# A change to a kernel

A Trainium2 kernel in raw Bass. Each change is traced through the code before it is run; then its result is given, and at the end why.

## The inputs

From the reference program:

~~~python
kernel_name = 'mk_conv_preact_d4_conv_nhwc32_db3b4f'
~~~

The reference program's inputs, by name, type and shape:

~~~text
x: float32 [16, 224, 224, 32]
L0_conv_W: float32 [32, 2]
L0_conv_b: float32 [2]
L1_conv_W: float32 [4, 3, 3, 32, 32]
L1_conv_b: float32 [4, 32]
L2_conv_R_real: float32 [32, 32, 32, 32]
L2_conv_R_imag: float32 [32, 32, 32, 32]
L2_conv_W: float32 [32, 32]
L2_conv_b: float32 [32]
L3_conv_R_real: float32 [32, 32, 32, 32]
L3_conv_R_imag: float32 [32, 32, 32, 32]
L3_conv_W: float32 [32, 32]
L3_conv_b: float32 [32]
~~~

## The kernel

This version passes the check below. Parts that the changes do not touch are left out, as marked.

~~~python
import concourse.bass as bass
from concourse import mybir
from contextlib import ExitStack
import numpy as np
f32 = mybir.dt.float32
bf16 = mybir.dt.bfloat16
i32 = mybir.dt.int32
ALU = mybir.AluOpType
ACT = mybir.ActivationFunctionType
AX = mybir.AxisListType
SIZE = 224
C = 32
P = 128
HR = SIZE // 2
QG = P // C
NBLK = SIZE // QG
BANK = 512
MODES = 32
KP = 2 * MODES
# ... lines 20 to 26 left out
def constants():
    r = np.arange(SIZE, dtype=np.float64)
    n = np.arange(MODES, dtype=np.float64)
    root = np.sqrt(1.0 / SIZE)
# ... lines 31 to 50 left out
    rows = np.zeros((QG, 32, 2, KP))
# ... lines 52 to 56 left out
    cols = np.zeros((2, 2, 32, 4, 2, MODES))
    for pair in range(4):
        for side in range(2 if pair < 3 else 1):
# ... lines 60 to 66 left out
    out = {
        "k_fwdr": fwdr.reshape(64, 4, KP), "k_dctj": dctj, "k_dcti": np.tile(dct, (4, 1)),
# ... lines 69 to 100 left out
def shift_conv_forward(nc, NB, x, w1, b1, w0, b0, con, statm, xpad, x2s, spec):
    ctx = ExitStack()
    with Semaphores(nc) as sems, ctx:
        def sb(name, shape, dt=f32):
            return ctx.enter_context(nc.sbuf_tensor("A_" + name, shape, dt))
        def sem(name):
            return sems.new("A_" + name)
        CHQ = 28
        TILES = 16
        UNITS = 14
# ... lines 111 to 114 left out
        OUTS = 2
        PIECES = (0, 4, 7, 11, 14)
# ... lines 117 to 121 left out
        sign = [sb(f"sign{i}", [P, (rows + 2) * LW], bf16) for i, rows in enumerate((16, 12))]
        rin = [sb(f"rin{i}", [P, CHQ * C]) for i in range(RING)]
        moved = sb("moved", [P, TN])
# ... lines 125 to 130 stand in the diff
        nx = sb("nx", [P, 1])
        addsum = sb("addsum", [P, TILES])
        convsum = [sb(f"convsum{i}", [P, UNITS]) for i in range(3)]
        convsq = [sb(f"convsq{i}", [P, UNITS]) for i in range(3)]
        mv = sb("mv", [P, 2])
        sm = sb("sm", [P, 32])
# ... lines 137 to 143 left out
        cbias = [sb(f"cbias{i}", [P, 1]) for i in range(3)]
        m1 = sb("m1", [P, 1])
# ... lines 146 to 152 stand in the diff
        zrow = early[0:29, 48 * C:48 * C + BANK]
        wtap = early[:, 64 * C:68 * C].rearrange("p (g c) -> p g c", c=C)
# ... lines 155 to 161 left out
        bias = sb("bias", [P, 1])
        epst = sb("epst", [P, 1])
# ... lines 164 to 170 stand in the diff
        off_ready = sem("off_ready")
        off_seen = sem("off_seen")
# ... lines 173 to 175 left out
        a_full = sem("a_full")
        a_copied = sem("a_copied")
# ... lines 178 to 183 stand in the diff
        rowspec_full = sem("rowspec_full")
        col_read = sem("col_read")
        spec_full = sem("spec_full")
        spec_sb = sem("spec_sb")
        spec_stored = sem("spec_stored")
        stored = [sem(f"stored{i}") for i in range(3)]
        mean_in = sem("mean_in")
        mean_out = sem("mean_out")
        var_in = sem("var_in")
        var_out = sem("var_out")
        nk_ready = sem("nk_ready")
# ... lines 195 to 197 left out
        wload = sem("wload")
        setup = sem("setup")
# ... lines 200 to 213 stand in the diff
            return TILES + 2 * TILES * (b + 1) + at
        def tile_loaded(b, at):
# ... lines 216 to 218 left out
        def junk_place(has_v, has_x):
# ... lines 220 to 233 left out
        def junk_y(b, n):
            if isinstance(b, int) and b >= NB - 2:
                return 4 * TILES + STEADY * (NB - 2) + UNITS * (b - NB + 2) + n
            return 4 * TILES + STEADY * b + PLACE[True, True]["y", n]
        def ring_base(b):
            if isinstance(b, int) and b == 0:
                return 0
            return 36 * b - 8
# ... lines 242 to 250 stand in the diff
        def piece_of(n):
            return [n < last for last in PIECES[1:]].index(True)
        def tile_view(q, k):
            t, ch = divmod(k, 8)
            lo, hi = (0, 16) if t == 0 else (16, 28)
            return lps(q)[:, lo:hi, 2 * CHQ * ch:2 * CHQ * (ch + 1)]
        @block.sync
        def _(sp):
# ... lines 259 to 264 left out
            def load(flat, k, slot):
                rows = flat.rearrange("(l f) c -> l (f c)", l=32)
                for i in range(QG):
                    first = i * SIZE + (k % 8) * CHQ
                    sp.dma_start(rin[slot][32 * i:32 * i + 32, :],
                                 rows[:, first * C:(first + CHQ) * C]).then_inc(in_full[slot], 16)
# ... lines 271 to 277 left out
            def store_spec(b):
                sp.wait_ge(spec_sb, b + 1)
                sp.sem_inc(off_seen, 1)
                plane = spec[bass.ds(b, 1)].rearrange("o p f -> (o p) f")
                planes = plane.rearrange("(g e c) (m y) -> g e m c y", g=4, e=2, m=16)
                for e in range(2):
                    for g in range(4):
                        sp.dma_start(planes[g, e],
                                     specout[64 * e + 16 * g:64 * e + 16 * g + 16, :].rearrange("m (c y) -> m c y", y=MODES)
                                     ).then_inc(spec_stored, 16)
# ... lines 288 to 291 left out
            sp.wait_ge(pad_done, 16 * (SIZE * C // BANK + 1))
            def body(b, has_x, has_tail):
                back = None
                for s in range(SLOTS):
                    for k in x_tiles(s) if has_x else ():
                        sp.wait_ge(tile_turned, tile_no(b, x_at(k)) - RING + 1)
                        sp.sem_inc(off_seen, 1)
                        load_x(b + 2, k, x_at(k) % RING)
                    for k in s_tiles(s):
                        if k == 0:
                            sp.wait_ge(off_ready, b + 2)
                            sp.sem_inc(off_seen, 1)
                            dy = sp.value_load(offi[0:1, 0:1], min_val=0, max_val=MAXOFF)
                            dx = sp.value_load(offi[0:1, 1:2], min_val=0, max_val=MAXOFF)
                            back = dy * SIZE + dx
                            sp.sem_inc(off_taken, 1)
# ... lines 308 to 314 stand in the diff
            with sp.Fori(0, (NB - 4) // 3) as i:
                for k in range(3):
# ... lines 317 to 321 left out
            sp.wait_ge(spec_stored, 8 * 16 * NB)
        @block.tensor
        def _(pe):
            pe.wait_ge(setup, 2)
            nc.tensor.matmul(mps[:, 0:1], wtap[0:C, :, :], mones[0:C, :], start=True, stop=False)
            nc.tensor.matmul(mps[:, 0:1], braw[:, :, :], ones[0:4, 0:1], start=False, stop=True).then_inc(mean_out, 1)
            def ring_item(seq):
                if not isinstance(seq, int) or seq >= 2:
                    pe.wait_ge(a_copied, seq - 1)
            def average(k, mats):
                pe.wait_ge(mean_in, k)
                for out, lhs, rhs in mats:
# ... lines 334 to 340 stand in the diff
                    average(k, [(mps[:, 4:5], con["k_pair"][:], sm[:, 2:3])])
                elif i == 3:
                    average(k, [(mps[:, 6:8], ones[0:C, :], wsc[:])])
                else:
                    average(k, [(mps[:, 8:9], con["k_pair"][:], sm[:, 8:9])])
            def lines(n, s, part, step, tap):
                c = piece_of(n)
# ... lines 348 to 354 stand in the diff
                top, bottom = slice(96, 128), slice(0, 32)
                def whole(s, tap):
                    return nc.tensor.matmul(banks[:, s, 0:LPN], cfull[:, tap, :], lines(n, s, slice(0, P), 0, tap),
# ... lines 358 to 372 left out
                whole(1, 2).then_inc(conv_full, 1)
            def turn_back(b, q, n):
# ... lines 375 to 391 stand in the diff
                    for G in (2 * p, 2 * p + 1):
                        g = G % 4
                        last = nc.tensor.matmul(vps[32 * g:32 * g + 32, :], con["k_dctj"][:, half, :],
                                                tout[G % OUTS][:, half, :], start=(half == 0), stop=(half == 1),
                                                skip_group_check=True)
                last.then_inc(tout_read, 1)
            rs = rowspec[:, :, :].rearrange("p n (r c) -> p (n r) c", c=C)
            def turn_spec(b, k, seq):
                if k == 0:
                    pe.wait_ge(rowspec_full, (b + 1) * NSPEC)
                ring_item(seq)
                pe.sem_inc(pe_seen, 1)
                for j in range(4):
                    last = nc.tensor.transpose(aps[k % 2][0:64, j * P:(j + 1) * P], rs[:, :, 16 * (k % 2) + 4 * (k // 2) + j], con["k_ident"][:])
# ... lines 406 to 440 stand in the diff
                for k in range(3):
                    body(3 * i + 1 + k, (1 + k) % 3, True, True, True, True)
# ... lines 443 to 450 stand in the diff
                n = 16 if k < 8 else 12
                return junk[:, 0:n * 2 * CHQ].rearrange("p (l f) -> p l f", l=n)
            def junk_free(number):
                if not isinstance(number, int) or number > 0:
                    act.wait_ge(junk_done, number)
            def sum_x(b, q, k, tile):
                act.wait_ge(tile_turned, tile + 1)
                junk_free(junk_x(b, ("sum", k)))
                nc.scalar.activation(junk_view(k), tile_view(q, k), ACT.Copy, accum_out=xsum[:, k:k + 1]).then_inc(junk_done, 1)
# ... lines 460 to 472 left out
            def copy_back(b, q, n):
                for half in range(2):
# ... lines 475 to 489 stand in the diff
                act.wait_ge(a_full, seq + 1)
                if k >= 1:
                    act.wait_ge(col_read, b * 7 + k)
                elif not isinstance(b, int) or b > 0:
                    act.wait_ge(spec_full, b)
# ... lines 495 to 501 stand in the diff
                act.wait_ge(conv_added, UNITS * b + n + 1)
# ... lines 503 to 505 left out
            def root(b):
                act.wait_ge(var_in, b + 2)
                nc.scalar.activation(sm[:, 4:5], sm[:, 3:4], ACT.Sqrt, bias=epst[:]).then_inc(var_out, 1)
            def lower(b, q):
                act.wait_ge(fix_ready, b + 2)
                for strip in (image[q][:, 0:4 * LPN], lps(q)[:, 4:28, 0:2 * CHQ]):
                    last = nc.scalar.activation(strip, strip, ACT.Identity, bias=nbias[:])
                last.then_inc(fixed, 1)
            for k in range(TILES):
                x_tile(0, 0, k, k)
            root(-1)
            lower(-1, 0)
            def body(b, q, has_v, has_s, has_x, has_tail):
# ... lines 519 to 543 stand in the diff
                for k in range(3):
# ... lines 545 to 555 left out
        def _(dve):
            at = {"base": 0, "n": 0}
            def link(ins):
                at["n"] += 1
                ins.then_inc(step, 1)
                dve.wait_ge(step, at["base"] + at["n"])
# ... lines 562 to 579 left out
            for i in range(QG):
                rows = slice(32 * i, 32 * i + 32)
# ... lines 582 to 585 left out
            dve.wait_ge(mean_out, 1)
            link(nc.vector.tensor_copy(bias[:], mps[:, 0:1]))
            def guess(b):
                dve.wait_ge(junk_done, junk_x(b, ("sum", 0)) + 1)
                nc.vector.tensor_scalar(nx[:], xsum[:, 0:1], -1.0 / TN, None, ALU.mult).then_inc(nx_ready, 1)
            def statistics(b, i, q):
                if i == 0:
                    dve.wait_ge(junk_done, junk_x(b + 1, ("square", TILES - 1)) + 1)
                    link(nc.vector.tensor_reduce(sm[:, 26:27], xsum[:], AX.X, ALU.add))
# ... lines 595 to 606 stand in the diff
                    link(nc.vector.scalar_tensor_tensor(out=sm[:, 2:3], in0=sm[:, 10:11], scalar=sm[:, 10:11], in1=mv[:, 1:2],
                                                        op0=ALU.mult, op1=ALU.add))
                    dve.sem_inc(mean_in, 1)
# ... lines 610 to 615 stand in the diff
                                                        in1=lin[:, 0:1], op0=ALU.mult, op1=ALU.mult))
                    nc.vector.tensor_scalar(nmean[:], sm[:, 0:1], -1.0, None, ALU.mult)
                    nc.vector.tensor_tensor(nbias[:], sm[:, 0:1], lin[:, 0:1], ALU.mult).then_inc(fix_ready, 1)
                    link(nc.vector.scalar_tensor_tensor(out=sm[:, 11:12], in0=sm[:, 1:2], scalar=sm[:, 0:1],
                                                        in1=lin[:, 0:1], op0=ALU.subtract, op1=ALU.mult))
                    link(nc.vector.tensor_scalar(wsc[:], w0s[:], sm[0:C, 11:12], None, ALU.mult))
                    dve.sem_inc(mean_in, 1)
                if i == 3:
# ... lines 624 to 632 left out
                    dve.sem_inc(off_ready, 1)
# ... lines 634 to 645 left out
            def add_shifted(b, q, k, at_tile):
# ... lines 647 to 656 left out
                lo = 0 if t == 0 else 4
                if ch == 0:
# ... lines 659 to 661 left out
                    if t == 0:
                        link(nc.vector.tensor_tensor(moved[:, 0:8 * CHQ], moved[:, 0:8 * CHQ], rmask[:], ALU.mult))
                elif t == 0:
                    link(nc.vector.scalar_tensor_tensor(out=moved[:, 0:8 * CHQ], in0=moved[:, 0:8 * CHQ], scalar=nmean[:],
                                                        in1=rmask[:], op0=ALU.add, op1=ALU.mult))
                dst = tile_view(q, k)
                nc.vector.scalar_tensor_tensor(out=dst, in0=m[:, lo:16, :], scalar=lin[:, 0:1], in1=dst, op0=ALU.mult,
# ... lines 669 to 675 stand in the diff
                                               op0=ALU.add, op1=ALU.add,
                                               accum_out=convsum[q][:, n:n + 1]).then_inc(conv_added, 1)
            def center(b):
                dve.wait_ge(shift_added, TILES * (b + 2))
# ... lines 680 to 699 stand in the diff
                dve.wait_ge(conv_added, (b + 1) * UNITS)
                dve.wait_ge(junk_done, junk_y(b, UNITS - 1) + 1)
# ... lines 702 to 704 left out
                var = statm[:, bass.ds(b, 1), 1:2].rearrange("p o s -> p (o s)")
# ... lines 706 to 712 stand in the diff
            for k in range(TILES):
                if k >= 8:
                    dve.wait_ge(junk_done, junk_x(0, ("square", k - 8)) + 1)
# ... lines 716 to 757 stand in the diff
            PER = 41
            start = at["n"]
            with dve.Fori(0, (NB - 4) // 3) as i:
                for k in range(3):
                    at["base"], at["n"] = start + (3 * i + k) * PER, 0
# ... lines 763 to 770 left out
        def _(pool):
            for g in range(QG):
                pool.dma_start(wraw[32 * g:32 * g + 32, :, :, :],
                               w1.rearrange("m h w i o -> i m (h w) o")).then_inc(wload, 16)
# ... lines 775 to 780 stand in the diff
        def sb(name, shape, dt=f32):
            return ctx.enter_context(nc.sbuf_tensor("M" + tag + name, shape, dt))
        def sem(name):
            return sems.new("M" + tag + name)
        CH = 4
        CHUNKS = 16 // CH
        CM = CH * MODES
        WB = 3
# ... lines 789 to 797 left out
        ps = [ctx.enter_context(nc.psum_tensor(f"M{tag}ps{i}", [P, BANK], f32)) for i in range(4)]
# ... lines 799 to 806 left out
        mean_in, mean_out = sem("mean_in"), sem("mean_out")
# ... lines 808 to 817 left out
        def _(sp):
            def load_weights(k):
                for high in range(2):
                    for po, src in enumerate((rre, rim)):
                        rows = src[:, :, 16 * high + CH * k:16 * high + CH * (k + 1), :]
                        sp.dma_start(wmode[k % WB][64 * high:64 * high + 32, 32 * po:32 * po + 32, :],
                                     rows.rearrange("i j a b -> j i (a b)")).then_inc(w_full[k % WB], 16)
# ... lines 825 to 841 left out
        def _(pe):
            pe.wait_ge(mean_in, 1)
            nc.tensor.matmul(sps[:, 0:NB], con["k_pair"][:], work[:, 3, :], start=True, stop=True).then_inc(mean_out, 1)
            pe.wait_ge(mean_in, 2)
            nc.tensor.matmul(sps[:, NB:2 * NB], con["k_pair"][:], work[:, 0, :], start=True, stop=True).then_inc(mean_out, 1)
            pe.wait_ge(mean_in, 3)
            pe.wait_ge(small_in, 16 * 2)
            nc.tensor.matmul(sps[0:C, 2 * NB:3 * NB], wts[:], work[0:C, 1, :], start=True, stop=True).then_inc(mean_out, 1)
            pe.wait_ge(zeroed, 1)
            n = 0
            for k in range(CHUNKS):
# ... lines 853 to 856 left out
                for a in range(CH):
                    if n >= 4:
                        pe.wait_ge(prod_copied, n - 3)
                    for bl in range(16):
                        for w in range(2):
                            local = a * MODES + 16 * w + bl
                            last = nc.tensor.matmul(ps[n % 4][64 * w:64 * w + 64, bl * 2 * NB:(bl + 1) * 2 * NB],
                                                    wmode[k % WB][:, :, local], moving[:, k * CM + local, :],
                                                    start=True, stop=True, skip_group_check=True)
                    last.then_inc(prod_full, 1)
                    n += 1
                if k < CHUNKS - WB:
                    pe.wait_ge(prod_full, n)
                    pe.sem_inc(used, 1)
        @block.scalar
        def _(act):
# ... lines 873 to 876 left out
            def same_rows(k):
                act.wait_ge(w_full[k % WB], w_loaded(k))
                for high in range(2):
                    g = 64 * high
                    last = nc.scalar.activation(wmode[k % WB][g + 32:g + 64, 32:64, :], wmode[k % WB][g:g + 32, 0:32, :],
                                                ACT.Copy)
                last.then_inc(w_same, 1)
            for k in range(WB):
                same_rows(k)
            for n in range(CHUNKS * CH):
# ... lines 887 to 890 left out
                for high in range(2):
                    last = nc.scalar.activation(
                        dst[:, :, high, :],
                        ps[n % 4][:, 0:32 * NB].rearrange("p (b h i) -> p b h i", h=2, i=NB)[:, :, high, :], ACT.Copy)
                last.then_inc(prod_copied, 1)
# ... lines 896 to 898 left out
        def _(dve):
            at = [0]
            def link(ins):
                at[0] += 1
                ins.then_inc(step, 1)
                dve.wait_ge(step, at[0])
            def neg_rows(k):
                dve.wait_ge(w_full[k % WB], w_loaded(k))
                for high in range(2):
                    g = 64 * high
                    last = nc.vector.tensor_scalar(wmode[k % WB][g + 32:g + 64, 0:32, :], wmode[k % WB][g:g + 32, 32:64, :],
                                                   -1.0, None, ALU.mult)
                last.then_inc(w_neg, 1)
            nc.vector.memset(epst[:], EPS)
            link(nc.vector.tensor_copy(work[:, 3, :], mean))
            dve.sem_inc(mean_in, 1)
            dve.wait_ge(mean_out, 1)
# ... lines 916 to 919 left out
            dve.sem_inc(mean_in, 1)
            dve.wait_ge(mean_out, 2)
            link(nc.vector.tensor_copy(work[:, 2, :], sps[:, NB:2 * NB]))
            dve.sem_inc(var_in, 1)
# ... lines 924 to 927 left out
            dve.sem_inc(mean_in, 1)
            neg_rows(0)
            dve.wait_ge(raw_in, 16 * NB)
            for k in range(CHUNKS):
                for high in range(2):
                    rows = slice(64 * high, 64 * high + 64)
# ... lines 934 to 939 left out
                dve.sem_inc(scaled, 1)
                if k + 1 < CHUNKS:
                    neg_rows(k + 1) if k + 1 < WB else None
            dve.wait_ge(mean_out, 3)
# ... lines 944 to 955 left out
def third_layer(nc, NB, tag, wt, con, gscale, mixed, src, dst, statm, spec):
    ctx = ExitStack()
    with Semaphores(nc) as sems, ctx:
        def sb(name, shape, dt=f32):
            return ctx.enter_context(nc.sbuf_tensor(tag + name, shape, dt))
        def sem(name):
            return sems.new(tag + name)
# ... lines 963 to 966 left out
        EVN = 4 * SIZE
# ... lines 968 to 974 left out
        specout = sb("specout", [P, BANK])
# ... lines 976 to 979 left out
        sm = sb("sm", [P, 8])
# ... lines 981 to 989 left out
        spec_stored = sem("spec_stored")
        nk_ready = sem("nk_ready")
# ... lines 992 to 1024 left out
        def _(sp):
            def load_mixed(b, par):
                sp.dma_start(vbuf[par][:], mixed[bass.ds(b, 1)].rearrange("o p m -> (o p) m")).then_inc(v_full[par], 16)
            def load(b, par, k):
                cols = slice(2 * EVN * k, 2 * EVN * (k + 1))
                sp.dma_start(im[par][:, cols], src[bass.ds(b, 1)].rearrange("o p m -> (o p) m")[:, cols]).then_inc(in_full[par][k], 16)
# ... lines 1031 to 1034 left out
            def body(b, par, first, last_image):
                if not first and not last_image:
                    sp.wait_ge(slot_taken, number(b - 2, ("inv", 1)) + 1)
                    load_mixed(b + 1, 1 - par)
                    sp.wait_ge(rout_full, b * 2 * POUT)
                    sp.sem_inc(sp_seen, 1)
                    sp.wait_ge(sq_done, b * EV)
                    sp.sem_inc(sp_seen, 1)
                    sp.wait_ge(stored[1 - par], (b - 1 - (1 - par)) * (GROUPS * 8) + GROUPS * 16)
                    sp.sem_inc(sp_seen, 1)
                    for k in range(GROUPS):
                        load(b + 1, 1 - par, k)
                if not first:
                    store_spec(b - 1)
            def store_spec(b):
                sp.wait_ge(slot_taken, number(b + 1, ("cols", 0)) + 1 if not isinstance(b, int) or b < NB - 1 else TAIL + POUT + 1)
                sp.dma_start(spec[bass.ds(b, 1)].rearrange("o p m -> (o p) m"), specout[:]).then_inc(spec_stored, 16)
# ... lines 1052 to 1059 left out
            sp.wait_ge(spec_stored, 16 * NB)
        @block.tensor
        def _(pe):
# ... lines 1063 to 1067 left out
            def small_inverse(par, t, bank):
                for w in range(2):
                    last = nc.tensor.matmul(bank[:, w, :], con["k_invs"][64 * w:64 * w + 64, t, :],
                                            vbuf[par][64 * w:64 * w + 64, :], start=True, stop=True, skip_group_check=True)
                last.then_inc(slot_full, 1)
            def forward_rows(b, p, bank):
                pe.wait_ge(rout_full, b * 2 * POUT + 2 * p + 2)
                sides = 2 if p < 3 else 1
                for hq in range(2):
                    for t in range(2):
                        for side in range(sides):
                            q0 = (32 * side + 16 * hq) * C
                            last = nc.tensor.matmul(bank[64 * side:64 * side + 64, hq, :], con["k_rowf"][:, t, :],
                                                    rout[p % 2][:, t, q0:q0 + BANK], start=(t == 0), stop=(t == 1),
                                                    skip_group_check=True)
                last.then_inc(slot_full, 1)
            def forward_cols(bank, turned):
                pe.wait_ge(slot_taken, turned + 1)
                for p in range(POUT):
                    k = P if p < 3 else 64
                    for h in range(2):
                        last = nc.tensor.matmul(bank[64 * h:64 * h + 64, 0, :], con["k_colf"][0:k, p, :],
                                                gbuf[p][0:k, BANK * h:BANK * h + BANK], start=(p == 0), stop=(p == POUT - 1),
                                                skip_group_check=True)
                last.then_inc(slot_full, 1)
# ... lines 1093 to 1095 left out
            def body(b, par, first, last_image):
                for k in range(GROUPS):
# ... lines 1098 to 1107 left out
                    for s in range(2):
# ... lines 1109 to 1111 left out
                        for lane in range(4):
                            rows = slice(32 * lane, 32 * lane + 32)
# ... lines 1114 to 1117 left out
                            if s == 1 and lane % 2 == 1:
                                last.then_inc(slot_full, 1)
# ... lines 1120 to 1141 left out
        def _(act):
            def store(b, par, k):
                cols = slice(2 * EVN * k, 2 * EVN * (k + 1))
                act.dma_start(dst[bass.ds(b, 1)].rearrange("o p m -> (o p) m")[:, cols],
                              im[par][:, cols]).then_inc(stored[par], 16)
            def body(b, par, first):
                for e in range(EV):
                    act.wait_ge(slot_taken, number(b, ("add", e)) + 1)
                    if e == 0:
                        act.wait_ge(nk_ready, b + 1)
                    if not first or e >= 2:
                        act.wait_ge(sq_done, b * EV + e - 1)
                    nc.scalar.activation(junk[e % 2][:], im[par][:, EVN * e:EVN * (e + 1)], ACT.Square,
                                         bias=nk[par][:], accum_out=sqs[par][:, e:e + 1]).then_inc(sq_done, 1)
                    if e % 2 == 1:
                        store(b, par, e // 2)
# ... lines 1158 to 1165 left out
        def _(dve):
            at = {"base": 0, "n": 0}
            def link(ins):
                at["n"] += 1
                ins.then_inc(step, 1)
                dve.wait_ge(step, at["base"] + at["n"])
# ... lines 1172 to 1174 left out
            def scale_weights(b, par):
                col = gscale[:, b:b + 1] if isinstance(b, int) else gscale[:, bass.ds(b, 1)]
                nc.vector.tensor_scalar(wnorm[par][:], wblk[:], col, None, ALU.mult).then_inc(w_ready, 1)
# ... lines 1178 to 1185 left out
            def turn_spec(b, n, bank):
                dve.wait_ge(slot_full, n + 1)
                if not isinstance(b, int) or b > 0:
                    dve.wait_ge(spec_stored, b * 16)
                nc.vector.transpose(specout[:], bank[:, 0, :]).then_inc(slot_taken, 1)
# ... lines 1191 to 1206 left out
            def statistics(b, par):
                at["base"], at["n"] = 4 * b, 0
                dve.wait_ge(sq_done, (b + 1) * EV)
                nc.vector.tensor_reduce(sm[:, 0:1], sums[par][:], AX.X, ALU.add)
                link(nc.vector.tensor_reduce(sm[:, 1:2], sqs[par][:], AX.X, ALU.add))
                mean = statm[:, bass.ds(b, 1), 0:1].rearrange("p o s -> p (o s)")
                var = statm[:, bass.ds(b, 1), 1:2].rearrange("p o s -> p (o s)")
                nc.vector.tensor_scalar(mean, sm[:, 0:1], 1.0 / NPIX, None, ALU.mult)
                link(nc.vector.tensor_scalar(sm[:, 2:3], sm[:, 0:1], 1.0 / NPIX, nk[par][:], ALU.mult, ALU.add))
                link(nc.vector.tensor_tensor(sm[:, 3:4], sm[:, 2:3], sm[:, 2:3], ALU.mult))
                link(nc.vector.scalar_tensor_tensor(out=var, in0=sm[:, 1:2], scalar=1.0 / NPIX, in1=sm[:, 3:4],
                                                    op0=ALU.mult, op1=ALU.subtract))
# ... lines 1219 to 1268 left out
def last_layer(nc, NB, tag, wt, con, gscale, mixed, src, dst):
    ctx = ExitStack()
    with Semaphores(nc) as sems, ctx:
        def sb(name, shape, dt=f32):
            return ctx.enter_context(nc.sbuf_tensor(tag + name, shape, dt))
        def sem(name):
            return sems.new(tag + name)
        GROUPS = NBLK // 8
        EV = 2 * GROUPS
        EVN = 4 * SIZE
        GRP = 8 * SIZE
        PIECEQ = 64
        PIECES = 4
        OUTS = 2 * PIECES
# ... lines 1283 to 1319 left out
            def body(b, par):
                if isinstance(b, int) and b == 0:
                    sp.wait_ge(slot_taken, 2)
                else:
                    sp.wait_ge(slot_taken, number(b - 1, inv_place(1)) + 1)
                load_mixed(b + 2, par)
                for k in range(GROUPS):
                    if k == 0:
                        sp.wait_ge(rout_full, OUTS * b + PIECES)
                    if k == FREED:
                        sp.wait_ge(rout_full, OUTS * b + OUTS)
                    load(b + 2, par, k)
# ... lines 1332 to 1430 left out
            def body(b, par, first, last_image):
                for e in range(EV):
                    add(b, par, e)
                    if e % 2 == 0 and e < 8 and not first:
                        turn_out(b - 1, 1 - par, 1, e // 2)
                    if e in (7, 9, 11, 13):
                        turn_out(b, par, 0, (e - 7) // 2)
                    if not last_image:
                        if e == 5:
                            scale_weights(b + 1, 1 - par)
                        if e in (5, 7):
                            t = (e - 5) // 2
                            turn_u(1 - par, t, number(b, inv_place(t)), slot(inv_place(t)))
# ... lines 1444 to 1458 left out
    NB = ins["x"].shape[0]
    ctx = ExitStack()
    with ctx:
        def sb(name, shape, dt):
            return ctx.enter_context(nc.sbuf_tensor(name, shape, dt))
# ... lines 1464 to 1478 left out
        for layer, tag, src, dst, last in (("L2_conv_", "B_", x2s, x3s, False), ("L3_conv_", "C_", x3s, out, True)):
# ... lines 1480 to 1504 left out
~~~

## The check

Each version is built for the chip and then run in the instruction-level simulator with its race detector on. The run must end, and the outputs must be finite and agree with the reference within bounds. A version can fail by a data race, a semaphore race, a deadlock, NaN or inf, wrong values, a read of memory that it has not written, or a refusal by the build. The simulator fills memory that was never written with NaN and refuses most reads of bytes that still belong to an earlier tile.

## Change 1, to the kernel above

~~~diff
--- before.py
+++ after.py
@@ -125,6 +125,7 @@
         tout = [sb(f"tout{i}", [HR, 2, BANK]) for i in range(OUTS)]
         rowspec = sb("rowspec", [P, NSPEC, BANK])
         colpart = sb("colpart", [64, BANK])
+        specout = sb("specout", [P, BANK])
         junk = sb("junk", [P, TN], bf16)
         xsum = sb("xsum", [P, TILES])
         xsq = sb("xsq", [P, TILES])
@@ -146,7 +147,6 @@
         nk = [sb(f"nk{i}", [P, 1]) for i in range(3)]
         offi = sb("offi", [P, 2], i32)
         wsc = sb("wsc", [C, 2])
-        specout = rowspec[:, 0, :]
         early = image[2]
         wraw = early[:, 0:36 * C].rearrange("p (m t c) -> p m t c", m=4, c=C)
         wsum = early[:, 36 * C:45 * C].rearrange("p (t c) -> p t c", c=C)
@@ -164,7 +164,8 @@
         cps = [ctx.enter_context(nc.psum_tensor(f"A_cps{i}", [P, 2, BANK], f32)) for i in range(2)]
         aps = [ctx.enter_context(nc.psum_tensor(f"A_aps{i}", [P, BANK], f32)) for i in range(2)]
         vps = ctx.enter_context(nc.psum_tensor("A_vps", [P, BANK], f32))
-        mps = ctx.enter_context(nc.psum_tensor("A_mps", [P, BANK], f32))
+        wps = ctx.enter_context(nc.psum_tensor("A_wps", [P, BANK], f32))
+        mps = wps[:, 0:16]
         in_full = [sem(f"in_full{i}") for i in range(RING)]
         tile_turned = sem("tile_turned")
         pad_done = sem("pad_done")
@@ -178,6 +179,8 @@
         fix_ready = sem("fix_ready")
         fixed = sem("fixed")
         sign_full = sem("sign_full")
+        sign_rest = sem("sign_rest")
+        pool_seen = sem("pool_seen")
         conv_full = sem("conv_full")
         conv_added = sem("conv_added")
         tout_read = sem("tout_read")
@@ -200,14 +203,15 @@
         block = ctx.enter_context(nc.Block())
         x_pix = x.rearrange("b r q c -> (b r q) c")
         pad_pix = xpad.rearrange("r q c -> (r q) c")
-        X_BY = [0, 2, 5, 7, 9, 11, 13, 14, 15, 16, 16, 16, 16, 16, 16, 16]
-        S_BY = [0, 0, 0, 1, 2, 3, 4, 6, 8, 10, 13, 16, 16, 16, 16, 16]
+        X_BY = [2, 4, 5, 7, 8, 10, 11, 13, 14, 16, 16, 16, 16, 16, 16, 16]
+        S_BY = [1, 2, 4, 5, 6, 7, 9, 10, 11, 12, 14, 15, 16, 16, 16, 16]
         def x_tiles(s):
             return range(X_BY[s - 1] if s else 0, X_BY[s])
         def s_tiles(s):
             return range(S_BY[s - 1] if s else 0, S_BY[s])
         def x_at(k):
-            return k + S_BY[[k < by for by in X_BY].index(True) - 1]
+            s = [k < by for by in X_BY].index(True)
+            return k + (S_BY[s - 1] if s else 0)
         def s_at(k, has_x):
             return k + (X_BY[[k < by for by in S_BY].index(True)] if has_x else 0)
         def tile_no(b, at):
@@ -242,9 +246,13 @@
         def ring_o(b, n, half):
             if isinstance(b, int) and b == 0:
                 return 2 * n + half
-            return 4 + half if n == 0 else 8 + 2 * n + half
+            return (3 + 4 * n if n < 3 else 8 + 2 * n) + half
         def ring_t(k):
-            return k if k < 4 else k + 2
+            return (0, 1, 2, 5, 6, 9, 10, 13)[k]
+        def average_no(b, i):
+            if i == 4:
+                return 4 * b + (8 if isinstance(b, int) and b == NB - 2 else 10)
+            return i if isinstance(b, int) and b == -1 else 4 * b + (4, 5, 7)[i - 1]
         def lps(q):
             return image[q].rearrange("p (l f) -> p l f", f=LPN)
         sg = [piece[:].rearrange("p (l f) -> p l f", f=LW) for piece in sign]
@@ -308,7 +316,7 @@
                         sp.wait_ge(tile_turned, tile_no(b, s_at(k, has_x)) - RING + 1)
                         sp.sem_inc(off_seen, 1)
                         load_shifted(b + 1, k, s_at(k, has_x) % RING, back)
-                    if has_tail and s == 4:
+                    if has_tail and s == 6:
                         store_spec(b - 1)
             body(-1, True, False)
             body(0, True, False)
@@ -334,7 +342,10 @@
                     last = nc.tensor.matmul(out, lhs, rhs, start=True, stop=True)
                 last.then_inc(mean_out, 1)
             def statistics(b, i):
-                k = 4 * (b + 1) + i
+                k = average_no(b, i)
+                done = b if i == 4 else b - 1
+                if not isinstance(done, int) or done > 0:
+                    pe.wait_ge(spec_sb, done)
                 if i == 1:
                     average(k, [(mps[:, 2:3], con["k_pair"][:], mv[:, 0:1]), (mps[:, 3:4], con["k_same"][:], mv[:, 0:1])])
                 elif i == 2:
@@ -348,7 +359,10 @@
                 first = 4 * (n - PIECES[c]) + s + 1 + step
                 return sg[c % 2][part, first:first + 3:2, 1 + tap:1 + tap + SIZE]
             def conv(b, n):
-                pe.wait_ge(sign_full, 4 * b + piece_of(n) + 1)
+                if piece_of(n) == 0:
+                    pe.wait_ge(sign_full, b + 1)
+                else:
+                    pe.wait_ge(sign_rest, 3 * b + piece_of(n))
                 if not isinstance(b, int) or b > 0 or n >= 2:
                     pe.wait_ge(conv_added, UNITS * b + n - 1)
                 banks = cps[n % 2]
@@ -375,17 +389,15 @@
                 pe.wait_ge(conv_added, UNITS * b + n + 1)
                 for half in range(2):
                     seq = ring_base(b) + ring_o(b, n, half)
+                    side = ring_o(b, n, half) % 2
                     ring_item(seq)
                     for l in range(4):
                         first = (2 * n + l // 2) * LPN + 2 * HR * half
-                        last = nc.tensor.transpose(aps[half][0:HR, l * P:(l + 1) * P],
+                        last = nc.tensor.transpose(aps[side][0:HR, l * P:(l + 1) * P],
                                                    image[q][:, first:first + 2 * HR].rearrange("p (j s) -> p s j", s=2)[:, l % 2, :], con["k_ident"][:])
                     last.then_inc(a_full, 1)
             def forward_cols(b, q, p):
-                if p == 0:
-                    if not isinstance(b, int) or b > 0:
-                        pe.wait_ge(spec_sb, b)
-                elif p % 2 == 0:
+                if p % 2 == 0:
                     pe.wait_ge(rowspec_full, b * NSPEC + p // 2)
                 pe.wait_ge(a_copied, ring_base(b) + ring_o(b, 2 * p + 1, 1) + 1)
                 for half in range(2):
@@ -406,35 +418,38 @@
                 last.then_inc(a_full, 1)
             def forward_rows(b, k, seq):
                 pe.wait_ge(a_copied, seq + 1)
+                if k == 0:
+                    pe.wait_ge(off_ready, min(b + 3, NB) if isinstance(b, int) else b + 3)
                 pe.sem_inc(pe_seen, 1)
                 cols = colpart[:].rearrange("p (c g y) -> p g c y", c=4, g=4)
                 side = slice(64 * (k % 2), 64 * (k % 2) + 64)
                 for g in range(4):
-                    last = nc.tensor.matmul(vps[side, P * (k // 2):P * (k // 2 + 1)], con["k_fwdr"][:, g, :], cols[:, g],
+                    last = nc.tensor.matmul(wps[side, P * (k // 2):P * (k // 2 + 1)], con["k_fwdr"][:, g, :], cols[:, g],
                                             start=(g == 0), stop=(g == 3), skip_group_check=True)
                 last.then_inc(spec_full if k == 7 else col_read, 1)
-            def spectrum(b, k0, base):
-                for k in range(k0, k0 + 4):
+            def spectrum(b, k, base):
+                if k > 0:
+                    forward_rows(b, k - 1, base + ring_t(k - 1))
+                if k < 8:
                     turn_spec(b, k, base + ring_t(k))
-                    if k > k0:
-                        forward_rows(b, k - 1, base + ring_t(k - 1))
-                forward_rows(b, k0 + 3, base + ring_t(k0 + 3))
             for i in (1, 2, 3):
                 statistics(-1, i)
             def body(b, q, has_v, has_s, has_x, has_tail):
                 for s in range(SLOTS):
                     if has_v and s < UNITS:
                         conv(b, s)
+                    if has_tail and s < 5:
+                        spectrum(b - 1, 2 * s, ring_base(b))
+                    if has_s and s == 13:
+                        statistics(b, 4)
                     if has_v and s >= 3 and s % 2 == 1:
                         forward_cols(b, q, (s - 3) // 2)
                     if has_v and 1 <= s <= UNITS:
                         turn_back(b, q, s - 1)
-                    if has_tail and s < 2:
-                        spectrum(b - 1, 4 * s, ring_base(b))
-                    if has_s and s == 12:
-                        statistics(b, 4)
-                    if has_x and s >= 13:
-                        statistics(b + 1, s - 12)
+                    if has_tail and s < 4:
+                        spectrum(b - 1, 2 * s + 1, ring_base(b))
+                    if has_x and s in (11, 12, 14):
+                        statistics(b + 1, {11: 1, 12: 2, 14: 3}[s])
             body(-1, 2, False, True, True, False)
             body(0, 0, True, True, True, False)
             with pe.Fori(0, (NB - 4) // 3) as i:
@@ -443,8 +458,11 @@
             body(NB - 3, (NB - 3) % 3, True, True, True, True)
             body(NB - 2, (NB - 2) % 3, True, True, False, True)
             body(NB - 1, (NB - 1) % 3, True, False, False, True)
-            for s in range(2):
-                spectrum(NB - 1, 4 * s, ring_base(NB - 1) + 36 - 2 * s)
+            for k in range(8):
+                turn_spec(NB - 1, k, ring_base(NB - 1) + 36 + k)
+                if k > 0:
+                    forward_rows(NB - 1, k - 1, ring_base(NB - 1) + 36 + k - 1)
+            forward_rows(NB - 1, 7, ring_base(NB - 1) + 36 + 7)
         @block.scalar
         def _(act):
             def junk_view(k):
@@ -475,15 +493,13 @@
                     act.wait_ge(a_full, ring_base(b) + ring_o(b, n, half) + 1)
                     if half == 0 and (not isinstance(b, int) or b > 0 or n >= OUTS):
                         act.wait_ge(tout_read, PAIRS * b + n // 2)
-                    nc.scalar.activation(tout[n % OUTS][:, half, :], aps[half][0:HR, :], ACT.Copy).then_inc(a_copied, 1)
+                    nc.scalar.activation(tout[n % OUTS][:, half, :], aps[ring_o(b, n, half) % 2][0:HR, :], ACT.Copy).then_inc(a_copied, 1)
             def store(b, q, g):
                 act.wait_ge(conv_added, UNITS * b + 2 * g + 2)
                 cols = slice(4 * LPN * g, 4 * LPN * (g + 1))
                 act.dma_start(x2s[bass.ds(b, 1)].rearrange("o p m -> (o p) m")[:, cols], image[q][:, cols]).then_inc(stored[q], 16)
             def copy_rows(b, n):
                 act.wait_ge(tout_read, PAIRS * b + min(2 * n + 2, PAIRS))
-                if n == 0 and (not isinstance(b, int) or b > 0):
-                    act.wait_ge(spec_stored, 8 * 16 * b)
                 rows = P if n < NSPEC - 1 else 64
                 nc.scalar.activation(rowspec[0:rows, n, :], vps[0:rows, :], ACT.Copy).then_inc(rowspec_full, 1)
             def copy_cols(b, k, seq):
@@ -495,7 +511,9 @@
                 nc.scalar.activation(colpart[:], aps[k % 2][0:64, :], ACT.Copy).then_inc(a_copied, 1)
             def copy_spec(b):
                 act.wait_ge(spec_full, b + 1)
-                nc.scalar.activation(specout, vps[:, :], ACT.Copy).then_inc(spec_sb, 1)
+                if not isinstance(b, int) or b > 0:
+                    act.wait_ge(spec_stored, 8 * 16 * b)
+                nc.scalar.activation(specout[:], wps[:, :], ACT.Copy).then_inc(spec_sb, 1)
             def square(b, q, n):
                 if n == 0:
                     act.wait_ge(nk_ready, b + 1)
@@ -519,25 +537,26 @@
                 for s in range(SLOTS):
                     if has_tail and s == 0:
                         copy_rows(b - 1, NSPEC - 1)
+                    if has_tail and s < 4:
+                        copy_cols(b - 1, 2 * s, ring_base(b) + ring_t(2 * s))
                     if has_v and 1 <= s <= UNITS:
                         copy_back(b, q, s - 1)
-                    if has_tail and s < 2:
-                        for k in range(4 * s, 4 * s + 4):
-                            copy_cols(b - 1, k, ring_base(b) + ring_t(k))
-                    if has_tail and s == 2:
+                    if has_tail and s < 4:
+                        copy_cols(b - 1, 2 * s + 1, ring_base(b) + ring_t(2 * s + 1))
+                    if has_tail and s == 5:
                         copy_spec(b - 1)
+                    if has_x and s == 13:
+                        root(b + 1)
                     if has_v and s >= 2 and s % 2 == 0:
                         store(b, q, (s - 2) // 2)
+                    if has_x and s == 14:
+                        lower(b + 1, (q + 2) % 3)
                     if has_v and 1 <= s <= UNITS:
                         square(b, q, s - 1)
                     if has_v and s in (5, 9, 13):
                         copy_rows(b, (s - 5) // 4)
                     for k in x_tiles(s) if has_x else ():
                         x_tile(b + 2, (q + 2) % 3, k, tile_no(b, x_at(k)))
-                    if has_x and s == 14:
-                        root(b + 1)
-                    if has_x and s == 15:
-                        lower(b + 1, (q + 2) % 3)
             body(-1, 2, False, True, True, False)
             body(0, 0, True, True, True, False)
             with act.Fori(0, (NB - 4) // 3) as i:
@@ -595,12 +614,13 @@
                     link(nc.vector.tensor_reduce(sm[:, 27:28], xsq[:], AX.X, ALU.add))
                     nc.vector.tensor_scalar(mv[:, 0:1], sm[:, 26:27], 1.0 / NPIX, None, ALU.mult)
                     link(nc.vector.tensor_scalar(sm[:, 28:29], sm[:, 26:27], 1.0 / NPIX, nx[:], ALU.mult, ALU.add))
-                    link(nc.vector.tensor_tensor(sm[:, 29:30], sm[:, 28:29], sm[:, 28:29], ALU.mult))
+                    link(nc.vector.tensor_scalar(sm[:, 29:30], sm[:, 28:29], sm[:, 28:29], None, ALU.mult))
                     link(nc.vector.scalar_tensor_tensor(out=mv[:, 1:2], in0=sm[:, 27:28], scalar=1.0 / NPIX, in1=sm[:, 29:30],
                                                         op0=ALU.mult, op1=ALU.subtract))
                     dve.sem_inc(mean_in, 1)
                     return
-                dve.wait_ge(mean_out, 4 * (b + 1) + 1 + i)
+                if i < 4:
+                    dve.wait_ge(mean_out, average_no(b, i) + 1)
                 if i == 1:
                     link(nc.vector.tensor_copy(sm[:, 0:2], mps[:, 2:4]))
                     link(nc.vector.tensor_tensor(sm[:, 10:11], mv[:, 0:1], sm[:, 0:1], ALU.subtract))
@@ -610,6 +630,7 @@
                 if i == 2:
                     link(nc.vector.tensor_copy(sm[:, 3:4], mps[:, 4:5]))
                     dve.sem_inc(var_in, 1)
+                if i == 4:
                     dve.wait_ge(var_out, b + 2)
                     link(nc.vector.reciprocal(lin[:, 0:1], sm[:, 4:5]))
                     link(nc.vector.scalar_tensor_tensor(out=lin[:, 1:2], in0=sm[:, 0:1], scalar=-1.0,
@@ -669,7 +690,7 @@
                                                op1=ALU.add, accum_out=addsum[:, k:k + 1]).then_inc(shift_added, 1)
             def add_conv(b, q, n):
                 if n + 1 in PIECES[1:4]:
-                    dve.wait_ge(sign_full, 4 * b + piece_of(n + 1) + 1)
+                    dve.wait_ge(sign_rest, 3 * b + piece_of(n + 1))
                 dve.wait_ge(conv_full, UNITS * b + n + 1)
                 dst = image[q][:, 2 * LPN * n:2 * LPN * (n + 1)].rearrange("p (f s) -> p s f", s=2)
                 nc.vector.scalar_tensor_tensor(out=dst, in0=cps[n % 2][:, :, 0:LPN], scalar=cbias[q][:], in1=dst,
@@ -680,20 +701,17 @@
                 link(nc.vector.tensor_reduce(sm[:, 8:9], addsum[:], AX.X, ALU.add))
                 dve.sem_inc(mean_in, 1)
             def centered(b, q):
-                dve.wait_ge(mean_out, 4 * (b + 1) + 5)
+                dve.wait_ge(mean_out, average_no(b, 4) + 1)
                 link(nc.vector.tensor_scalar(m1[:], mps[:, 8:9], 1.0 / NPIX, None, ALU.mult))
                 nc.vector.scalar_tensor_tensor(out=nk[q][:], in0=m1[:], scalar=-1.0, in1=cbias[q][:],
                                                op0=ALU.mult, op1=ALU.subtract).then_inc(nk_ready, 1)
-            def signs(q, c):
-                rows, lines = sg[c % 2], lps(q).rearrange("p l (j s) -> p l s j", s=2)
-                lo, hi = 2 * PIECES[c], 2 * PIECES[c + 1]
-                for edge, lp, s in ((0, lo - 1, 1), (2 * (hi - lo) + 1, hi, 0)):
-                    if 0 <= lp < 2 * UNITS:
-                        nc.vector.tensor_scalar(rows[:, edge, 2:2 + SIZE], lines[:, lp, s, :], m1[:], 2.0, ALU.is_ge, ALU.mult)
-                    else:
-                        nc.vector.memset(rows[:, edge, 2:2 + SIZE], 1.0)
+            def signs(q):
+                rows, lines = sg[0], lps(q).rearrange("p l (j s) -> p l s j", s=2)
+                hi = 2 * PIECES[1]
+                nc.vector.memset(rows[:, 0, 2:2 + SIZE], 1.0)
+                nc.vector.tensor_scalar(rows[:, 2 * hi + 1, 2:2 + SIZE], lines[:, hi, 0, :], m1[:], 2.0, ALU.is_ge, ALU.mult)
                 for s in range(2):
-                    last = nc.vector.tensor_scalar(rows[:, 1 + s:1 + s + 2 * (hi - lo):2, 2:2 + SIZE], lines[:, lo:hi, s, :],
+                    last = nc.vector.tensor_scalar(rows[:, 1 + s:1 + s + 2 * hi:2, 2:2 + SIZE], lines[:, 0:hi, s, :],
                                                    m1[:], 2.0, ALU.is_ge, ALU.mult)
                 last.then_inc(sign_full, 1)
             def image_statistics(b, q):
@@ -706,7 +724,7 @@
                 link(nc.vector.tensor_scalar(sm[:, 22:23], sm[:, 20:21], 1.0 / NPIX, None, ALU.mult))
                 nc.vector.tensor_copy(mean, sm[:, 22:23])
                 link(nc.vector.tensor_scalar(sm[:, 23:24], sm[:, 22:23], nk[q][:], None, ALU.add))
-                link(nc.vector.tensor_tensor(sm[:, 24:25], sm[:, 23:24], sm[:, 23:24], ALU.mult))
+                link(nc.vector.tensor_scalar(sm[:, 24:25], sm[:, 23:24], sm[:, 23:24], None, ALU.mult))
                 link(nc.vector.scalar_tensor_tensor(out=sm[:, 25:26], in0=sm[:, 21:22], scalar=1.0 / NPIX, in1=sm[:, 24:25],
                                                     op0=ALU.mult, op1=ALU.subtract))
                 nc.vector.tensor_copy(var, sm[:, 25:26])
@@ -716,42 +734,43 @@
                 turn_x(0, k, k % RING, 64 * (k // RING + 1))
                 if k == 2:
                     guess(0)
-            for i in range(4):
+            for i in (0, 1, 2, 4, 3):
                 statistics(-1, i, 0)
             def body(b, q, third, has_v, has_s, has_x, has_tail):
                 nxt, far = (q + 1) % 3, (q + 2) % 3
                 for s in range(SLOTS):
-                    if has_v and s < UNITS:
+                    if has_v and 0 < s < UNITS:
                         add_conv(b, q, s)
                     if has_tail and s == 3:
                         image_statistics(b - 1, far)
-                    if has_v and s in (1, 4, 7):
-                        signs(q, (s + 2) // 3)
+                    if has_x and s in (11, 12):
+                        statistics(b + 1, s - 11, far)
+                    if has_x and s == 13:
+                        statistics(b + 1, 2, far)
                     for k in x_tiles(s) if has_x else ():
                         if k == 0 and has_tail:
                             dve.wait_ge(stored[far], 16 * GROUPS * (third + 1))
                             dve.wait_ge(junk_done, junk_y(b - 1, UNITS - 1) + 1)
                             dve.wait_ge(a_copied, ring_base(b))
-                        if k == 3:
+                        if k == 2:
                             guess(b + 2)
                         if k >= 8:
                             dve.wait_ge(junk_done, junk_x(b + 2, ("square", k - 8)) + 1)
                         turn_x(far, k, x_at(k) % RING, tile_loaded(b, x_at(k)))
+                    if has_v and s == 0:
+                        add_conv(b, q, s)
                     for k in s_tiles(s) if has_s else ():
                         add_shifted(b, nxt, k, s_at(k, has_x))
                     if has_s and s == 12:
                         center(b)
                     if has_s and s == 13:
+                        if has_v:
+                            dve.wait_ge(sign_rest, 3 * (b + 1))
                         centered(b, nxt)
-                        if has_v:
-                            dve.wait_ge(conv_full, UNITS * (b + 1))
-                        signs(nxt, 0)
+                        signs(nxt)
                     if has_x and s == 13:
-                        statistics(b + 1, 0, far)
+                        statistics(b + 1, 4, far)
                     if has_x and s == 14:
-                        statistics(b + 1, 1, far)
-                    if has_x and s == 15:
-                        statistics(b + 1, 2, far)
                         statistics(b + 1, 3, far)
             body(-1, 2, None, False, True, True, False)
             body(0, 0, None, True, True, True, False)
@@ -775,6 +794,32 @@
             pool.dma_start(braw[:, :, :], b1[:, None, :].to_broadcast([4, QG, C])).then_inc(wload, 16)
             pool.dma_start(w0s[:], w0).then_inc(wload, 16)
             pool.dma_start(b0s[:], b0[None, :].to_broadcast([P, 2])).then_inc(wload, 16)
+            def signs(b, q, c):
+                if c == 1:
+                    pool.wait_ge(nk_ready, b + 1)
+                    if not isinstance(b, int) or b > 0:
+                        pool.wait_ge(conv_full, UNITS * b)
+                else:
+                    pool.wait_ge(conv_full, UNITS * b + PIECES[c - 1])
+                rows, lines = sg[c % 2], lps(q).rearrange("p l (j s) -> p l s j", s=2)
+                lo, hi = 2 * PIECES[c], 2 * PIECES[c + 1]
+                pool.sem_inc(pool_seen, 1)
+                for edge, lp, s in ((0, lo - 1, 1), (2 * (hi - lo) + 1, hi, 0)):
+                    if lp < 2 * UNITS:
+                        nc.gpsimd.tensor_scalar(rows[:, edge, 2:2 + SIZE], lines[:, lp, s, :], m1[:], 2.0, ALU.is_ge, ALU.mult)
+                    else:
+                        nc.gpsimd.memset(rows[:, edge, 2:2 + SIZE], 1.0)
+                for s in range(2):
+                    last = nc.gpsimd.tensor_scalar(rows[:, 1 + s:1 + s + 2 * (hi - lo):2, 2:2 + SIZE], lines[:, lo:hi, s, :],
+                                                   m1[:], 2.0, ALU.is_ge, ALU.mult)
+                last.then_inc(sign_rest, 1)
+            def body(b, q):
+                for c in (1, 2, 3):
+                    signs(b, q, c)
+            body(0, 0)
+            with pool.Fori(0, (NB - 1) // 3) as i:
+                for k in range(3):
+                    body(3 * i + 1 + k, (1 + k) % 3)
 def mix_modes(nc, NB, rre, rim, wt, bb, con, statm, gscale, spec, mixed, tag):
     ctx = ExitStack()
     with Semaphores(nc) as sems, ctx:
~~~

### Trace

1. The hunks in order.
- New `specout` tensor of [P, 512] f32; the alias on `rowspec[:, 0, :]` goes.
- PSUM: new `wps` bank, with `mps = wps[:, 0:16]`.
- New semaphores `sign_rest` and `pool_seen`.
- New `X_BY`, `S_BY`, `x_at`; new `ring_o`, `ring_t`, `average_no`.
- SP: spectrum store at slot 6.
- PE: averages renumbered, with a `spec_sb` wait; `conv` waits on two sign semaphores; `aps` side follows the ring; spectrum goes to `wps`, spread over slots 0 to 4.
- ACT: `copy_cols`, `copy_spec`, `root`, `lower` moved.
- DVE: statistics split into steps 0, 1, 2, 4, 3 and moved; `signs` only for piece 0; two squares become `tensor_scalar`.
- Pool: sign pieces 1 to 3.

2. Space. Banks: `cps` 2x2, `aps` 2, `vps` 1, `wps` 1, total 8, all used. SBUF grows by 2048 bytes per partition; the total cannot be formed from the printed lines.

3. Transpose ring. In a body with tail, PE issues turn_spec 0 and 1 (places 0, 1); turn_spec 2 (2), turn_back 0 (3, 4), turn_spec 3 (5); turn_spec 4 (6), turn_back 1 (7, 8), turn_spec 5 (9); turn_spec 6 (10), turn_back 2 (11, 12), turn_spec 7 (13); turn_back 3 (14, 15), up to turn_back 13 (34, 35). `ring_t` is `(0, 1, 2, 5, 6, 9, 10, 13)`, `ring_o` gives 3, 7, 11, then 14. ACT copies in the same order. The parity of `ring_t(k)` equals `k % 2` and `ring_base` is even, so both users pick the right bank, and `pe.wait_ge(a_copied, seq - 1)` covers the previous use of it. The tail uses base + 36 + k with the same parity. Closed.

4. Sign pieces. Does Pool read lines before DVE adds the convolution? Piece 1 reads lines 7 to 14; unit 3 owns line 7 and its add waits `sign_rest` 3b+1. Piece 2 reads 13 to 22; the add of unit 6 waits 3b+2. Piece 3 reads 21 to 27; the add of unit 10 waits 3b+3. Writes: piece 1 into `sg[1]` waits `conv_full` 14b, piece 2 into `sg[0]` waits 14b+4, piece 3 waits 14b+7. Rows 16 and 12 fit. DVE's next piece 0 into `sg[0]` no longer has its own `conv_full` wait, but `add_conv(b, q, 13)` in the same slot waited 14b+14. `m1` is rewritten only after `dve.wait_ge(sign_rest, 3 * (b + 1))`, and Pool's first read follows `nk_ready` b+1, signalled after the linked write. Operands are all SBUF, legal for Pool. No cycle: piece 2 needs conv 3, which needs two adds, and neither of those adds needs piece 2. Closed.

5. `vps`, `rowspec`, `specout`. `forward_cols` at p=0 waits `rowspec_full` 4b, so the last `copy_rows` of the previous image is done; at p=2, 4, 6 it waits for copies in ACT slots 5, 9, 13, each needing pairs done in PE slots up to 5, 9, 13. `copy_spec` waits `spec_stored` 128b before overwriting `specout`. SP stores at slot 6 after ACT slot 5, with tiles up to slot 6 already requested. Closed.

6. Average numbers. Setup uses 1, 2, 3. Body -1 on PE: (0,1)=4, (0,2)=5, (-1,4)=6, (0,3)=7. Body 0: 8, 9, 10, 11. Body NB-2 has only (NB-2,4) = 4(NB-2)+8, the next number. DVE raises `mean_in` after step 0, step 1, `center`, step 4: matching inputs `mv`, `sm[:, 2:3]`, `sm[:, 8:9]`, `wsc`. Link counts per body do not change. Numbers close.

7. Spectrum against averages in `wps`. The first `forward_rows` of image b-1 in body b waits `off_ready` b+2, raised by step 3 of the previous body, after that body's DVE reads of `mps`; lines 624 to 632, with the read itself, are left out. In body NB-1 the count stops at NB, but `conv(NB-1, 0)` waited `sign_full` NB, which follows `centered`. The averages of body b wait `spec_sb` b, so `copy_spec` has finished. The final spectrum follows `copy_cols` on ACT, which is behind `copy_spec` in that queue. Closed.

8. Averages against DVE's own reads of `mps`: is each read finished before PE's next write into the bank? Body -1, DVE in order:
- slot 12: step 1 waits `mean_out` 5, copies `mps[:, 2:4]`, raises `mean_in` to 5;
- slot 12: last shifted tile, then `center(-1)` raises `mean_in` to 6;
- slot 13: step 2 waits `mean_out` 6, then `tensor_copy(sm[:, 3:4], mps[:, 4:5])`.

PE: average 5 writes `mps[:, 4:5]` and raises `mean_out` to 6. At slot 13 `statistics(-1, 4)` waits `mean_in` 6 and writes `mps[:, 8:9]`. That wait is met by `center`, which comes before the copy of column 4. The copy waits only for 6, not for the 7 that average 6 gives. Neither access waits on the other.

9. Could something else order them? In body -1 `has_v` is false, so no conv or add stands between. The extra `spec_sb` wait is skipped, since `done` is -1. Average 5 was due during the last shifted tile, so `mean_out` is probably 6 already; raising `mean_in` to 6 then releases both the PE matmul and, directly after, the DVE copy. They can overlap closely in time. In later bodies `add_conv(b, q, 13)` sits before the copy but orders it only after conv 13, which PE issues before the average; the pair stays unordered.

10. Is it a conflict? Columns 4 and 8 are different bytes, but both lie in bank `wps` and both cover all 128 partitions. The Trainium skill (PSUM page) states that a TensorE write and a VectorE read on one bank and quadrant at once collide even at disjoint columns, and that guarding must be by bank and quadrant. In the old order every `mean_in` increment came after the previous result had been read; moving step 1 ahead of `center`, with step 2 still behind it, broke that.

11. Remaining: average (b+1,3) waits a `mean_in` raised by step 4, after both reads in slot 13; ordered. `root` at ACT slot 13 waits `var_in` b+3 from DVE slot 13, and step 4 waits `var_out` b+3; ACT needs only PE's slot-13 transposes, which need adds already done. `lower` follows `fix_ready`. No deadlock. `nx` is rewritten at k=2 of slot 1; ACT's sum of tile 0 in slot 0 does not depend on later DVE slots. The squares as `tensor_scalar` compute the same product.

12. Weighing: the arithmetic, counts and sign hand-over close. One fault stands, met first in body -1 and repeated up to body NB-3: DVE reads `mps[:, 4:5]` while PE may write `mps[:, 8:9]` in the same bank, with no semaphore between. The expected outcome is a reported data race of the bank-conflict kind; the remaining doubt is whether disjoint columns of one bank are flagged.

Verdict before the run: it fails with a data race (chance of passing: 42 in 100).

### Result

The version failed with a data race.

~~~text
PsumBankConflict: PSUM bank conflict (core 0): DVE READ(A_wps) and the earlier PE WRITE(A_wps) both use PSUM bank 7, partitions 0-31, and nothing orders them: the earlier instruction is PE instruction #10 and engine DVE is only synchronized with PE instructions through #9.
Prior Instruction I-4626 :  PE Matmult wait:S[A_mean_in]>=6 out=[dt.float32@A_wps_set+8:[[512, 128], [1, 1]]] in=[dt.float32@A_sm_set+8:[[32, 128], [1, 1]], dt.float32@a_k_pair_set:[[128, 128], [1, 128]]] start_tensor_calc=True stop_tensor_calc=True tile_size=(128, 128) tile_position=(0, 0)  update:S[A_mean_out]++1
Current Instruction I-12011 : DVE TensorCopy wait:S[A_mean_out]>=6 out=[dt.float32@A_sm_set+3:[[32, 128], [1, 1]]] in=[dt.float32@A_wps_set+4:[[512, 128], [1, 1]]]  update:S[A_step]++1
~~~

## Trying a fix

Steps 8 and 10 found this fault. PE instruction #10, `Matmult` into `A_wps_set+8`, waits `A_mean_in` 6, which `center(-1)` raises at DVE slot 12. The DVE `TensorCopy` of `A_wps_set+4` waits only `A_mean_out` 6, hence bank 7 unordered. A repair must raise that `A_mean_in` after step 2's linked copy.

~~~diff
--- before.py
+++ after.py
@@ -762,7 +762,6 @@
                     for k in s_tiles(s) if has_s else ():
                         add_shifted(b, nxt, k, s_at(k, has_x))
-                    if has_s and s == 12:
+                    if has_s and s == 13:
                         center(b)
-                    if has_s and s == 13:
                         if has_v:
                             dve.wait_ge(sign_rest, 3 * (b + 1))
~~~

`center` now follows step 2 in DVE slot 13, so its `mean_in` increment comes after the linked copy of column 4, and every printed increment follows the read of the previous result. Average numbers and link counts stay. PE slot 13 issues conv 13 before it waits for `center`, and step 2 needs only PE slot 12, so no cycle appears. The chief risk is a second fault hidden by this early stop, in the Pool pieces or left-out lines. Chance of passing: 77 in 100.

The patched version passed the check.

The run confirms that raising `mean_in` in `center` after step 2's linked copy closes the conflict; the hidden second fault did not appear (simulator only, not run on a chip). It is a cure. The try's "must" is too strong, since a copy that waited for `mean_out` to count average `(b, 4)` as well would also order the pair. Average `(b, 4)` can no longer overlap step 2, and in body NB-2, which has no step 2, `center` also moves without need. The forecast's "every printed increment follows the read" leans, for step 3, on left-out lines 624 to 632. No other printed place needs mending.

## Why change 1 failed

The deciding rule is in the Trainium skill's PSUM page: a TensorE write and a VectorE access must be kept apart per bank and quadrant, whatever the bytes. The kernel before the change also had `mps` in one bank, but ran step 2 at slot 15, after `centered` at slot 13. On a chip, the same page reports error 1004 and wrong read data for such an overlap.

The trace in hindsight. Steps 8 to 10 decided it, and they hold. Step 9's "probably 6 already" is a guess about timing and was not needed. Step 2's SBUF total and step 7's offset read rested on left-out lines; the patched version keeps the new tensor, so the space suffices. The result settles step 12's doubt: disjoint columns of one bank are flagged. Step 9's repetition in later bodies is not shown by the message, which names one pair in body -1. Step 11's finding of no deadlock fits the pass, though there `center` runs a slot later.

To carry over. When small PE results share one PSUM bank and their reads are moved, check for each read that semaphores order every matmul into the same bank and quadrants either before it or after it, not only the matmul that produced the column being read. A matmul that an earlier increment has already released must have completed before the read.
